# A change to a kernel

A Trainium2 kernel in raw Bass. Each change is traced through the code before it is run; then its result is given, and at the end why.

## The inputs

From the reference program:

~~~python
kernel_name = 'mk_flamingo_gated_d2_seqx_r4_a4b20e'
~~~

The reference program's inputs, by name, type and shape:

~~~text
x: float32 [16, 256, 256]
ctx_1024: float32 [16, 256, 256]
itok_BxSx2_0_63: int32 [16, 256, 2]
mask_Bx1xSxS2_ik1: int32 [16, 1, 256, 256]
g_xattn: float32 [2]
g_ffn: float32 [2]
L0_xattn_Wq: float32 [256, 256]
L0_xattn_bq: float32 [256]
L0_xattn_Wk: float32 [256, 256]
L0_xattn_bk: float32 [256]
L0_xattn_Wv: float32 [256, 256]
L0_xattn_bv: float32 [256]
L0_xattn_Wp: float32 [256, 256]
L0_xattn_bp: float32 [256]
L0_ffn_gate_w: float32 [8, 256]
L0_ffn_gate_bias: float32 [8]
L0_ffn_w1: float32 [8, 512, 256]
L0_ffn_w2: float32 [8, 256, 512]
L0_ffn_w3: float32 [8, 512, 256]
L0_ffn_sw1: float32 [512, 256]
L0_ffn_sw2: float32 [256, 512]
L0_ffn_sw3: float32 [512, 256]
L1_xattn_W_q: float32 [256, 1024]
L1_xattn_b_q: float32 [1024]
L1_xattn_W_k: float32 [256, 1024]
L1_xattn_b_k: float32 [1024]
L1_xattn_W_v: float32 [256, 1024]
L1_xattn_b_v: float32 [1024]
L1_xattn_W_o: float32 [1024, 256]
L1_xattn_b_o: float32 [256]
L1_ffn_clip_x: float32 [1]
L1_ffn_clip_down: float32 [1]
L1_ffn_w_gate: float32 [704, 256]
L1_ffn_w_up: float32 [704, 256]
L1_ffn_w_down: float32 [256, 704]
~~~

## The kernel

This version passes the check below. Parts that the changes do not touch are left out, as marked.

~~~python
import concourse.bass as bass
from concourse import mybir
from contextlib import ExitStack
import math
import numpy as np
F32 = mybir.dt.float32
F16 = mybir.dt.float16
BF16 = mybir.dt.bfloat16
I32 = mybir.dt.int32
U32 = mybir.dt.uint32
ACT = mybir.ActivationFunctionType
ALU = mybir.AluOpType
AX = mybir.AxisListType
B, S, D = 16, 256, 256
P = 128
TILES = B * S // P
KD = D // P
H = 16
EPS = 1e-5
ROUND = 1.5 * 2.0 ** 23
class Counter:
    def __init__(self, sem, per, start=1):
        self.sem, self.per, self.start = sem, per, start
    def wait(self, eng, b, k):
        eng.wait_ge(self.sem, b * self.per + k + self.start)
class Chain:
    def __init__(self, sem, per):
        self.sem, self.per = sem, per
# ... lines 29 to 40 left out
    def sb(self, name, shape, dt=F32):
        return self.ctx.enter_context(self.nc.sbuf_tensor(f"{self.tag}_{name}", shape, dt))
    def ps(self, name, shape, dt=F32):
        return self.ctx.enter_context(self.nc.psum_tensor(f"{self.tag}_{name}", shape, dt))
    def sem(self, name):
        sem = self.nc.alloc_semaphore(f"{self.tag}_{name}")
        Scope.taken.append(sem)
        return sem
    def counter(self, name, per, start=1):
        sig = Counter(self.sem(name), per, start)
        if start:
            self.nc.sync.sem_inc(sig.sem, start)
        return sig
    def chain(self, name, per):
        return Chain(self.sem(name), per)
def end_of_part(nc):
    nc.clear_and_free_semaphores(list(Scope.taken))
    Scope.taken.clear()
    nc.all_engine_barrier()
def three_products(nc, out, a_hi, a_lo, b_hi, b_lo, chunks):
    n = 0
    last = None
# ... lines 63 to 67 left out
def setup_phase(nc, ctx, X, x_d, itok_d, g_x_d, g_f_d, consts):
# ... lines 69 to 82 left out
    inv = (1.0 / (np.float32(100.0) ** (np.arange(0, 8, 2, dtype=np.float32) / np.float32(8)))).astype(np.float32)
# ... lines 84 to 86 left out
    with nc.Block() as block:
        @block.sync
        def _(sp):
            sp.dma_start(pos_i[:], itok_d.rearrange("(t p) c -> p t c", p=P)).then_inc(pos_in, 16)
            sp.dma_start(graw[:, 0:2], g_x_d.partition_broadcast(P)).then_inc(g_in, 16)
            sp.dma_start(graw[:, 2:4], g_f_d.partition_broadcast(P)).then_inc(g_in, 16)
            sp.dma_start(X[:], x_d.rearrange("(t p) d -> p t d", p=P)).then_inc(x_in, 16)
            sp.wait_ge(x_in, 16)
# ... lines 95 to 113 left out
        def _(dve):
# ... lines 115 to 132 left out
            nc.vector.tensor_scalar(mag[:], mag[:], -1.0, math.pi / 2, ALU.mult, ALU.add).then_inc(reduced, 1)
# ... lines 134 to 145 left out
        def _(act):
            act.wait_ge(g_in, 32)
            nc.scalar.activation(gates[:], graw[:], ACT.Tanh)
            act.wait_ge(reduced, 1)
            nc.scalar.activation(sn[:], red[:], ACT.Sin).then_inc(sin_ready, 1)
            nc.scalar.activation(cs[:], mag[:], ACT.Sin).then_inc(sin_ready, 1)
def tile_stats(nc, X, st, t):
    return nc.vector.bn_stats(st[:, bass.ds(t, 1), :].rearrange("p a s -> p (a s)"), X[:, bass.ds(t, 1), :].rearrange("p a d -> p (a d)"))
def layernorm_stats(nc, ctx, tag, X, st, mean, rstd, whole=False):
# ... lines 155 to 188 left out
        def _(act):
            act.wait_ge(var_ready, 1)
            nc.scalar.activation(t[:], v[:], ACT.Sqrt).then_inc(root_ready, 1)
def load_split(nc, ctx, tag, jobs, width, beside=None):
# ... lines 193 to 197 left out
    with nc.Block() as block:
        @block.sync
        def _(sp):
            for n, (src, hi, lo) in enumerate(jobs):
                if n >= NS:
                    sp.wait_ge(lo_ready, n - NS + 1)
                sp.dma_start(stage[n % NS][:, 0:width].rearrange("p (a b) -> p a b", a=src.shape[1]), src)\
                    .then_inc(loaded[n % NS], 16)
        @block.scalar
        def _(act):
            for n, (src, hi, lo) in enumerate(jobs):
                act.wait_ge(loaded[n % NS], 16 * (n // NS + 1))
                nc.scalar.activation(hi, stage[n % NS][:], ACT.Copy).then_inc(hi_ready, 1)
        @block.vector
        def _(dve):
            for n, (src, hi, lo) in enumerate(jobs):
                dve.wait_ge(hi_ready, n + 1)
                nc.vector.tensor_tensor(lo, stage[n % NS][:], hi, ALU.subtract).then_inc(lo_ready, 1)
                if beside:
                    beside[1](dve, n, len(jobs))
        if beside:
            @block.gpsimd
            def _(pool):
                beside[0](pool)
# ... lines 222 to 229 left out
def pipeline(eng, front, back):
# ... lines 231 to 237 left out
    with eng.Fori(0, B // 2 - 1) as i:
# ... lines 239 to 243 left out
def attention0(nc, ctx, X, mean, rstd, ctxT_d, w_d, bias_d, consts):
# ... lines 245 to 248 left out
    bias = s.sb("bias", [P, 4, D])
# ... lines 250 to 287 left out
    k_raw, q_raw, v_ready = s.counter("k_raw", 1), s.counter("q_raw", 1), s.counter("v_ready", 1)
    stack_ready = s.counter("stack_ready", 3)
    k32_ready, k16_ready = s.counter("k32_ready", 4), s.counter("k16_ready", 4)
    q16_ready, q32_ready = s.counter("q16_ready", 2), s.counter("q32_ready", 4)
    s_full, s_max = s.counter("s_full", 16), s.counter("s_max", 16)
    t_full, p_ready = s.counter("t_full", 16), s.counter("p_ready", 16)
    pv_full, pv_out = s.counter("pv_full", 4), s.counter("pv_out", 4)
# ... lines 295 to 302 stand in the diff
                      *([{t: [scores(2 * k, 2 * k + 2)]} for k, t in enumerate(SC)] if scores else []), {LAST: [last]}, {AHEAD: ahead})
    def back_order(st, pv, lag, end):
        return spread(TURNS, *([{t: [lambda p2=p2: st(p2)]} for p2, t in enumerate(ST)] if st else []),
                      *([{t + lag: [lambda g=g: pv(g)]} for g, t in enumerate(PV)] if pv else []), *[{t: [do]} for t, do in zip(END, end)])
    with nc.Block() as block:
        @block.sync
        def _(sp):
            for i, n in enumerate("qkvp"):
                sp.dma_start(bias[:, i, :], bias_d[n].partition_broadcast(P)).then_inc(consts_in, 16)
            src = ctxT_d.rearrange("(k p) t -> p k t", p=P)
            with sp.Fori(0, B) as b:
                ctx_lo.wait(sp, b, 0)
                sp.dma_start(ctxin[:], src[:, :, bass.ts(b, S)]).then_inc(ctx_in.sem, 16)
        @block.gpsimd
        def _(pool):
            zeroed = [Qst, Kst, Qst16, *Vst, Q16[0], Q16[1]]
            for t in zeroed:
                nc.gpsimd.memset(t[:], 0.0).then_inc(cleared, 1)
            pool.wait_ge(cleared, len(zeroed))
            for t in Vst:
                nc.gpsimd.memset(t[:, :, :, dh:dh + 1], 1.0).then_inc(cleared, 1)
            nc.gpsimd.memset(Kst[:, :, :, MROW:MROW + 1], 1.0).then_inc(cleared, 1)
            with pool.Fori(0, B) as b:
                ctx_hi.wait(pool, b, 1)
                nc.gpsimd.tensor_tensor(cl[:], ctxin[:], ch[:], ALU.subtract).then_inc(ctx_lo.sem, 1)
# ... lines 328 to 437 left out
        def _(act):
            act.wait_ge(cleared, CLEARED)
            act.wait_ge(keys_cleared, 4)
            def context_high(b, first):
# ... lines 442 to 444 left out
                nc.scalar.activation(ch[:], ctxin[:], ACT.Copy).then_inc(ctx_hi.sem, 1)
            def ahead(b):
                return [lambda: context_high(b + 1, False)] if not isinstance(b, int) or b < B - 1 else []
            def front(b, par):
                def inputs():
                    f_full.wait(act, b, 1)
                    nc.scalar.activation(xh[:].rearrange("p k t -> p (k t)"), pF[0][:], ACT.Copy).then_inc(x_hi.sem, 1)
# ... lines 452 to 458 left out
                def q32_copies():
                    for q in range(4):
                        f_full.wait(act, b, 11 + q)
                        nc.scalar.activation(Q32[par][:, 2 * q:2 * q + 2, :].rearrange("p a t -> p (a t)"), Q32_BANKS[q],
                                             ACT.Copy).then_inc(q32_ready.sem, 1)
                return front_order([inputs, none, k_copies], None, q32_copies, ahead(b))
            def back(b, par):
                def exps(p2):
                    pv_full.wait(act, b, max(p2 // 2 - 1, 0))
                    for h in (2 * p2, 2 * p2 + 1):
                        t_full.wait(act, b, h + 1)
                        nc.scalar.activation(PT[h % 8][:], pT[h % 2][:], ACT.Exp, scale=float(dh) ** -0.5).then_inc(p_ready.sem, 1)
                def finish():
                    g_full.wait(act, b, 3)
                    nc.scalar.activation(oh[:].rearrange("p k t -> p (k t)"), pG[:], ACT.Copy).then_inc(o_hi.sem, 1)
# ... lines 474 to 477 left out
        def _(dve):
# ... lines 479 to 494 left out
            def front(b, par):
# ... lines 496 to 511 left out
                def inputs():
                    front_steps.begin(b)
                    x_hi.wait(dve, b, 1)
                    nc.vector.tensor_tensor(xl[:].rearrange("p k t -> p (k t)"), pF[0][:], xh[:].rearrange("p k t -> p (k t)"),
                                            ALU.subtract).then_inc(x_lo.sem, 1)
                    f_full.wait(dve, b, 2)
                    nc.vector.tensor_tensor(raw[:], pF[1][:].rearrange("p (t d) -> p t d", t=2),
                                            bias[:, 1:2, :].broadcast_to([P, 2, D]), ALU.add).then_inc(k_raw.sem, 1)
# ... lines 520 to 524 left out
                def inputs_rest():
                    f_full.wait(dve, b, 3)
                    nc.vector.tensor_tensor(Vst[par][:, :, :, 0:dh], pF[0][:].rearrange("p (t h d) -> p t h d", t=2, h=H),
                                            bias[:, 2:3, :].rearrange("p a (h d) -> p a h d", h=H).broadcast_to([P, 2, H, dh]), ALU.add).then_inc(v_ready.sem, 1)
                    f_full.wait(dve, b, 4)
                    stack_ready.wait(dve, b, 1)
                    nc.vector.tensor_tensor(raw[:], pF[1][:].rearrange("p (t d) -> p t d", t=2),
                                            bias[:, 0:1, :].broadcast_to([P, 2, D]), ALU.add).then_inc(q_raw.sem, 1)
# ... lines 533 to 555 left out
                def maxima(k0, k1):
                    def go():
                        for k in range(k0, k1):
                            s_full.wait(dve, b, k + 1)
                            nc.vector.reduce_max(M[:, k % 2, k - k % 2:k - k % 2 + 2], pS[k % 2][:], AX.X).then_inc(s_max.sem, 1)
# ... lines 561 to 565 left out
            def back(b, par):
# ... lines 567 to 579 left out
                def low():
                    o_hi.wait(dve, b, 1)
                    nc.vector.tensor_tensor(ol[:].rearrange("p k t -> p (k t)"), pG[:], oh[:].rearrange("p k t -> p (k t)"),
                                            ALU.subtract).then_inc(o_lo.sem, 1)
# ... lines 584 to 595 left out
def attention1(nc, ctx, X, mean, rstd, ctxT_d, mask_d, maskT_d, w_d, bias_d, consts, combine):
# ... lines 597 to 624 left out
    V = [s.sb(f"V{i}", [P, 2, INNER]) for i in range(2)]
# ... lines 626 to 657 left out
    ST, PV = (1, 2, 4, 6, 8, 10, 12, 13), (3, 5, 7, 9, 11, 12, 13, 14)
    KEYS, VALUES, QUERIES = (0, 1, 2, 3), (3, 4, 5, 6), (6, 7, 8, 9)
    def front_order(first, keys, values, queries, scores, last, more={}):
# ... lines 661 to 664 left out
    with nc.Block() as block:
        @block.sync
        def _(sp):
            sp.dma_start(bqk[:, 0, :], bias_d["q"]).then_inc(consts_in, 16)
            sp.dma_start(bqk[:, 1, :], bias_d["k"]).then_inc(consts_in, 16)
            sp.dma_start(bv[:], bias_d["v"].partition_broadcast(P)).then_inc(consts_in, 16)
            sp.dma_start(bo[:], bias_d["o"].partition_broadcast(P)).then_inc(consts_in, 16)
            src = ctxT_d.rearrange("(k p) t -> p k t", p=P)
            mq = mask_d.rearrange("(t p) k -> p t k", p=P)
            mk = maskT_d.rearrange("(t p) q -> p t q", p=P)
            with sp.Fori(0, B) as b:
                ctx_lo.wait(sp, b, 0)
                sp.dma_start(ctxin[:], src[:, :, bass.ts(b, S)]).then_inc(ctx_in.sem, 16)
                masks.wait(sp, b, 0)
                sp.dma_start(maskin[:, 0, :, :], mq[:, bass.ds(2 * b, 2), :]).then_inc(mask_in.sem, 16)
                sp.dma_start(maskin[:, 1, :, :], mk[:, bass.ds(2 * b, 2), :]).then_inc(mask_in.sem, 16)
        @block.gpsimd
        def _(pool):
# ... lines 683 to 691 left out
            def context_low(b):
                ctx_hi.wait(pool, b, 1)
                nc.gpsimd.tensor_tensor(cl[:], ctxin[:], ch[:], ALU.subtract).then_inc(ctx_lo.sem, 1)
# ... lines 695 to 698 left out
            def back(b, par):
                def low(p2):
                    o_hi.wait(pool, b, p2 + 1)
                    nc.gpsimd.tensor_tensor(ol[:, p2, :], ON[:, p2 % 2, :], oh[:, p2, :], ALU.subtract).then_inc(o_lo.sem, 1)
# ... lines 703 to 707 left out
        def _(pe):
            pe.wait_ge(cleared, CLEARED)
            pe.wait_ge(keys_cleared, 4)
            def front(b, par):
# ... lines 712 to 732 left out
                def values(n):
                    j, half = n // 2, n % 2
# ... lines 735 to 759 left out
            def back(b, par):
# ... lines 761 to 780 left out
                def project(p2):
                    o_lo.wait(pe, b, p2 + 1)
                    for j in range(2):
                        ts = slice(j * P, (j + 1) * P)
# ... lines 785 to 810 left out
        def _(act):
# ... lines 812 to 814 left out
            def context_high(b, first):
# ... lines 816 to 818 left out
                nc.scalar.activation(ch[:], ctxin[:], ACT.Copy).then_inc(ctx_hi.sem, 1)
            def ahead(b):
                return [lambda: context_high(b + 1, False)] if not isinstance(b, int) or b < B - 1 else []
            def front(b, par):
                def inputs():
                    f_full.wait(act, b, 1)
                    nc.scalar.activation(xh[:].rearrange("p k t -> p (k t)"), pF[0][:], ACT.Copy).then_inc(x_hi.sem, 1)
# ... lines 826 to 863 left out
        def _(dve):
# ... lines 865 to 878 left out
            def front(b, par):
# ... lines 880 to 896 left out
                def values(n):
                    j, half = n // 2, n % 2
# ... lines 899 to 953 left out
def moe_router(nc, ctx, X, mean, rstd, XT, gwh, gwl, rows_d, L, consts):
# ... lines 955 to 957 left out
    pX = [s.ps(f"pX{i}", [P, 2, KD, P], F16) for i in range(2)]
    pL = [s.ps(f"pL{i}", [P, NE]) for i in range(2)]
    xn_ready, hi_ready, lo_ready = s.counter("xn_ready", 1), s.counter("hi_ready", 1), s.counter("lo_ready", 1)
    xt_full, xt_ready, l_full, l_out = s.counter("xt_full", 1), s.counter("xt_ready", 1), s.counter("l_full", 1), s.counter("l_out", 1)
# ... lines 962 to 964 left out
    with nc.Block() as block:
        @block.sync
        def _(sp):
            with sp.Fori(0, TILES // 2) as i:
                for q in range(2):
                    t = 2 * i + q
                    lo_ready.wait(sp, t, 1)
                    sp.dma_start(rows[bass.ds(t, 1), :, :].rearrange("a p d -> (a p) d"), row[q][:].rearrange("p a d -> p (a d)"))\
                        .then_inc(stored[q].sem, 16)
            for q in range(2):
                stored[q].wait(sp, TILES // 2, 0)
        @block.vector
        def _(dve):
# ... lines 978 to 986 left out
            def keep(t, q):
                xt_full.wait(dve, t, 1)
                nc.vector.tensor_copy(XT[:, :, :, bass.ts(t, P)], pX[q][:]).then_inc(xt_ready.sem, 1)
# ... lines 990 to 1002 left out
        def _(act):
            def high(t, q, pair):
                xn_ready.wait(act, t, 1)
                if pair is not None:
                    stored[q].wait(act, pair, 0)
                    xt_full.wait(act, t, -1)
                nc.scalar.activation(row[q][:, 0, :], xn[q][:], ACT.Copy).then_inc(hi_ready.sem, 1)
            def logits(t, q):
                l_full.wait(act, t, 1)
                nc.scalar.activation(L[:, bass.ds(t, 1), :].rearrange("p a e -> p (a e)"), pL[q][:], ACT.Copy).then_inc(l_out.sem, 1)
# ... lines 1013 to 1021 left out
        def _(pe):
            def transposes(t, q, first=False):
# ... lines 1024 to 1029 left out
                last.then_inc(xt_full.sem, 1)
# ... lines 1031 to 1049 left out
def moe_route(nc, ctx, L, gb_d, gates, consts, tok, POS, GW, ETAB):
# ... lines 1051 to 1059 left out
    before, ones = s.sb("before", [P, P], BF16), s.sb("ones", [P, P], BF16)
# ... lines 1061 to 1074 left out
    with nc.Block() as block:
        @block.sync
        def _(sp):
            sp.dma_start(gb[:], gb_d.partition_broadcast(P)).then_inc(gb_in, 16)
        @block.gpsimd
        def _(pool):
            nc.gpsimd.memset(before[:], 0.0).then_inc(iotas, 1)
            nc.gpsimd.memset(ones[:], 1.0).then_inc(iotas, 1)
            nc.gpsimd.iota(eidx_i[:], pattern=[[0, TILES], [1, NE]], base=0, channel_multiplier=0).then_inc(iotas, 1)
            nc.gpsimd.iota(steps_i[:], pattern=[[0, NE], [P, TILES]], base=0, channel_multiplier=0).then_inc(iotas, 1)
            nc.gpsimd.iota(sid_i[:], pattern=[[1, SLOT_TILES]], base=0, channel_multiplier=0).then_inc(iotas, 1)
            nc.gpsimd.iota(tok_i[:], pattern=[[P, TILES]], base=0, channel_multiplier=1).then_inc(iotas, 1)
            pool.wait_ge(iotas, 6)
            nc.gpsimd.affine_select(out=before[:], in_=before[:], compare_op=ALU.is_ge, fill=1.0, base=0,
                                    pattern=[[-1, P]], channel_multiplier=1).then_inc(iotas, 1)
        @block.scalar
        def _(act):
            act.wait_ge(exp_in, 1)
            nc.scalar.activation(sc[:], tmp[:], ACT.Exp).then_inc(exp_out, 1)
        @block.tensor
        def _(pe):
            pe.wait_ge(counts_in, 1)
            nc.tensor.matmul(pC[:, 0:256], before[:], picked[:].rearrange("p t e -> p (t e)"), start=True, stop=True)
            nc.tensor.matmul(pC[:, 256:512], ones[:], picked[:].rearrange("p t e -> p (t e)"), start=True, stop=True)\
                .then_inc(counted, 1)
        @block.vector
        def _(dve):
# ... lines 1102 to 1113 left out
            V.tensor_tensor(tmp[:], L[:], over_e(mx[:]), ALU.subtract).then_inc(exp_in, 1)
# ... lines 1115 to 1133 left out
            V.tensor_tensor(picked[:], oh[0][:], oh[1][:], ALU.add).then_inc(counts_in, 1)
# ... lines 1135 to 1166 left out
def slot_table(nc, ctx, slots_d, tok, POS, IDS, ident):
    s = Scope(nc, ctx, "st")
    NB = 4
# ... lines 1170 to 1182 left out
    def on_pool(pool):
        nc.gpsimd.memset(zero[:], 0.0).then_inc(zero_ready, 1)
        pool.wait_ge(zeroed, 16)
        def scatter(i, first):
            for q in range(NB):
                k, half = q % TOPK, q // TOPK
# ... lines 1189 to 1191 left out
                nc.gpsimd.tensor_copy(idx[q][:], POS[:, k, bass.ds(t, 1)]).then_inc(copied, 1)
                nc.gpsimd.tensor_copy(val[q][:], tok[:, bass.ds(t, 1)]).then_inc(copied, 1)
# ... lines 1194 to 1218 left out
def mlp_phase(nc, ctx, tag, n, X, XT, W1, W3, W2, consts, routed, beside=None):
# ... lines 1220 to 1224 left out
    pY = s.ps("pY", [P, D])
    gate_full, up_full = s.counter("gate_full", 1), s.counter("up_full", 1)
    silu_ready, h_ready = s.counter("silu_ready", 1), s.counter("h_ready", 1)
    ht_full, hh_ready, hl_ready = s.counter("ht_full", 1), s.counter("hh_ready", 1), s.counter("hl_ready", 1)
    y_full, y_out = s.counter("y_full", 1), s.counter("y_out", 1)
    if routed:
# ... lines 1231 to 1235 left out
        pX = s.ps("pX", [P, 2, KD, P], F16)
# ... lines 1237 to 1239 left out
        xt_full, xt_ready = s.counter("xt_full", 1), s.counter("xt_ready", 1)
    with nc.Block() as block:
        if routed:
            @block.gpsimd
            def _(pool):
                def gather(st, q):
                    nc.gpsimd.tensor_copy(idx[q][:], IDS[:, bass.ds(st, 1)]).then_inc(idx_ready.sem, 1)
                    idx_ready.wait(pool, st, 1)
                    nc.gpsimd.nop(nofuse=True)
                    nc.gpsimd.indirect_dma_start(out=xg[q][:].rearrange("p a d -> p (a d)"), out_offset=None, in_=rows_d,
                                                 in_offset=bass.IndirectOffsetOnAxis(ap=idx[q][:], axis=0))\
                        .then_inc(gathered[q].sem, 16)
                for q in range(4):
                    gather(q, q)
                with pool.Fori(1, n // 4) as i:
                    for q in range(4):
                        xt_full.wait(pool, i * 4, q - 3)
                        gather(i * 4 + q, q)
            @block.sync
            def _(sp):
                yv = y_d.rearrange("(s p) d -> s p d", p=P)
                with sp.Fori(0, n // 4) as i:
                    for q in range(4):
                        st = i * 4 + q
                        y_out.wait(sp, st, 1)
                        sp.dma_start(yv[bass.ds(st, 1), :, :].rearrange("a p d -> (a p) d"), yb[q][:]).then_inc(stored[q].sem, 16)
                for q in range(4):
                    stored[q].wait(sp, n // 4, 0)
        if beside:
            @block.sync
            def _(sp):
                beside[0](sp)
            @block.gpsimd
            def _(pool):
                beside[1](pool)
        @block.tensor
        def _(pe):
            def xt_transposes(st, q, it):
# ... lines 1278 to 1282 left out
                last.then_inc(xt_full.sem, 1)
# ... lines 1284 to 1287 left out
            def down(st):
                e = expert(st)
                hl_ready.wait(pe, st, 1)
                y_out.wait(pe, st, 0)
                three_products(nc, pY[:], lambda k: hh[:, k, :], lambda k: hl[:, k, :],
                               lambda k: W2[0][:, e, k, :].rearrange("p a n -> p (a n)"),
                               lambda k: W2[1][:, e, k, :].rearrange("p a n -> p (a n)"), FK).then_inc(y_full.sem, 1)
            def step(st, q, turn, first, last_one):
# ... lines 1296 to 1312 left out
                h_ready.wait(pe, st, 1)
# ... lines 1314 to 1323 left out
        def _(act):
            def step(st, q, turn, first, last_one):
                gate_full.wait(act, st, 1)
                h_ready.wait(act, st, 0)
                nc.scalar.activation(SG[:], pG[:], ACT.Silu).then_inc(silu_ready.sem, 1)
                ht_full.wait(act, st, 1)
                nc.scalar.activation(hh[:].rearrange("p k t -> p (k t)"), pH[:], ACT.Copy).then_inc(hh_ready.sem, 1)
            steps_of(act, n, step)
        @block.vector
        def _(dve):
            def xt_copy(st, q):
                xt_full.wait(dve, st, 1)
                nc.vector.tensor_copy(xt[q % 2][:], pX[:]).then_inc(xt_ready.sem, 1)
            def result(st, q, it):
                y_full.wait(dve, st, 1)
                if routed:
                    stored[q].wait(dve, it, 0)
                    nc.vector.tensor_copy(yb[q][:], pY[:]).then_inc(y_out.sem, 1)
                else:
                    x = X[:, bass.ds(st, 1), :].rearrange("p a d -> p (a d)")
                    nc.vector.scalar_tensor_tensor(x, pY[:], gates[:, 2:3], x, ALU.mult, ALU.add).then_inc(y_out.sem, 1)
            def step(st, q, turn, first, last_one):
# ... lines 1346 to 1354 left out
                nc.vector.tensor_tensor(h[:], SG[:], pU[:], ALU.mult).then_inc(h_ready.sem, 1)
# ... lines 1356 to 1358 left out
                nc.vector.tensor_tensor(hl[:].rearrange("p k t -> p (k t)"), pH[:], hh[:].rearrange("p k t -> p (k t)"),
                                        ALU.subtract).then_inc(hl_ready.sem, 1)
# ... lines 1361 to 1365 left out
            y_out.wait(dve, n, 0)
def moe_combine(nc, ctx, X, st, POS, GW, y_d):
    s = Scope(nc, ctx, "mc")
    NB = 8
# ... lines 1370 to 1374 left out
    added = s.counter("added", NB)
    def on_pool(pool):
        with pool.Fori(0, ROUNDS) as i:
            added.wait(pool, i, 0)
            for q in range(NB):
                nc.gpsimd.tensor_copy(idx[q][:], POS[:, q % TOPK, bass.ds(i * (NB // TOPK) + q // TOPK, 1)]).then_inc(idx_ready, 1)
# ... lines 1381 to 1385 left out
    def on_dve(dve, part, parts):
        with dve.Fori(ROUNDS * part // parts, ROUNDS * (part + 1) // parts) as i:
            for q in range(NB):
# ... lines 1389 to 1391 left out
                added.wait(dve, i, q)
                nc.vector.scalar_tensor_tensor(x, y[q][:], GW[:, q % TOPK, bass.ds(t, 1)], x, ALU.mult, ALU.add).then_inc(added.sem, 1)
                if q % TOPK == TOPK - 1:
                    added.wait(dve, i, q + 1)
# ... lines 1396 to 1425 left out
IT = -(-I1 // P)
LASTROWS = I1 - (IT - 1) * P
BLK = 512
QMAX = 127.0
def quant_weights(nc, ctx, wg_d, wu_d, wd_d, WG, WU, WD, sg, su, WDS, consts):
# ... lines 1431 to 1444 left out
    with nc.Block() as block:
        @block.sync
        def _(sp):
            for n, src in ((0, wg_d), (1, wu_d)):
                sp.dma_start(nat[n][:, 0:IT - 1, :], src[0:(IT - 1) * P, :].rearrange("(m p) d -> p m d", p=P)).then_inc(loaded, 16)
                sp.wait_ge(padded, n + 1)
                sp.dma_start(nat[n][0:LASTROWS, IT - 1, :], src[(IT - 1) * P:I1, :]).then_inc(loaded, 16)
            sp.dma_start(natd[:], wd_d.rearrange("(k p) i -> p k i", p=P)).then_inc(loaded, 16)
        @block.gpsimd
        def _(pool):
            for n in range(2):
                nc.gpsimd.memset(nat[n][:, IT - 1, :], 1.0).then_inc(padded, 1)
            nc.gpsimd.memset(ones[:], 1.0).then_inc(padded, 1)
        @block.vector
        def _(dve):
# ... lines 1460 to 1463 left out
            for src, m, r, sc, dst, cols in ((nat[0], mx[0], rv[0], sg, q[0], IT), (nat[1], mx[1], rv[1], su, q[1], IT),
# ... lines 1465 to 1468 left out
                for i in range(cols):
                    ch.link(dve, V.tensor_scalar(src[:, i, :], src[:, i, :], r[:, i:i + 1], QMAX, ALU.mult, ALU.min))
                ch.link(dve, V.tensor_scalar(src[:], src[:], -QMAX - 1.0, ROUND, ALU.max, ALU.add))
                V.tensor_scalar(dst[:], src[:], ROUND, None, ALU.subtract).then_inc(ready, 1)
# ... lines 1473 to 1477 left out
        def _(pe):
            n = 0
            for w in range(2):
                pe.wait_ge(ready, w + 1)
                for m0 in (0, 4):
                    pe.wait_ge(out, max(n - 1, 0))
                    for m in range(m0, min(m0 + 4, IT)):
# ... lines 1485 to 1500 left out
        def _(act):
            n = 0
            for W in (WG, WU):
                for m0 in (0, 4):
                    w = min(4, IT - m0)
                    act.wait_ge(full, n + 1)
                    nc.scalar.activation(W[:, :, m0 * P:(m0 + w) * P], pW[n % 2][:, :, 0:w * P], ACT.Copy).then_inc(out, 1)
                    n += 1
            for m0 in (0, 3):
                act.wait_ge(full, n + 1)
                for m in range(m0, m0 + 3):
                    rows = min(P, I1 - m * P)
                    last = nc.scalar.activation(WD[0:rows, m, :].rearrange("p (k n) -> p k n", k=KD),
                                                pW[n % 2][0:rows, :, (m - m0) * P:(m - m0 + 1) * P], ACT.Copy)
# ... lines 1515 to 1517 left out
            nc.scalar.activation(WDS[:], pD[:], ACT.Copy)
def ffn1(nc, ctx, X, mean, rstd, w_d, clip_d, out_d, consts):
    ident, ident16, identb, gates = consts[0], consts[1], consts[2], consts[7]
    s = Scope(nc, ctx, "f1")
    WG, WU = s.sb("WG", [P, KD, IT * P], BF16), s.sb("WU", [P, KD, IT * P], BF16)
    WD = s.sb("WD", [P, IT, D], BF16)
    sg, su = s.sb("sg", [P, IT]), s.sb("su", [P, IT])
    WDS = s.sb("WDS", [P, D])
    with ExitStack() as c2:
        quant_weights(nc, c2, w_d["g"], w_d["u"], w_d["d"], WG, WU, WD, sg, su, WDS, consts)
    NBLK = B * S // BLK
    TB = BLK // P
    XQT = s.sb("XQT", [P, KD, B * S], BF16)
    clip = s.sb("clip", [P, 2])
# ... lines 1532 to 1537 stand in the diff
        col_ready, row_full, top_ready, all_full, st = (s.sem(f"{name}{x}") for x in ("col", "rowf", "topr", "allf", "st"))
        def on_pe(pe):
            pe.wait_ge(col_ready, 1)
            nc.tensor.transpose(pR[:], col, ident[:]).then_inc(row_full, 1)
            pe.wait_ge(top_ready, 1)
            nc.tensor.matmul(pB[:], ones[:], top[:], start=True, stop=True).then_inc(all_full, 1)
        def on_dve(dve, scale_done):
            ch = Chain(st, 0)
            ch.begin(0)
            dve.wait_ge(row_full, 1)
            nc.vector.reduce_max(top[:], pR[:], AX.X).then_inc(top_ready, 1)
            dve.wait_ge(all_full, 1)
            ch.link(dve, nc.vector.tensor_tensor(scale[:, which:which + 1], pB[:], sig[:, which:which + 1], ALU.mult))
            ch.link(dve, nc.vector.tensor_scalar(scale[:, which:which + 1], scale[:, which:which + 1], 1.0 / QMAX, None, ALU.mult))
            nc.vector.reciprocal(inv[:, which:which + 1], scale[:, which:which + 1]).then_inc(scale_done, 1)
        return col_ready, on_pe, on_dve
    with ExitStack() as c2:
        s2 = Scope(nc, c2, "f2")
        XN = s2.sb("XN", [P, TILES, D])
        mx, mcol = s2.sb("mx", [P, TILES]), s2.sb("mcol", [P, 1])
# ... lines 1558 to 1564 stand in the diff
        col_ready, scale_pe, scale_dve = scale_steps("a", 0, mcol[:])
        s.ctx = keep
        with nc.Block() as block:
            @block.sync
            def _(sp):
                sp.dma_start(clip[:, 0:1], clip_d[0].partition_broadcast(P)).then_inc(clip_in, 16)
# ... lines 1571 to 1598 stand in the diff
                dve.wait_ge(sig_done, 1)
                V.reciprocal(sig[:], sig[:]).then_inc(sig_done, 1)
# ... lines 1601 to 1614 stand in the diff
                        n = i * 2 + q
                        q_ready.wait(pe, n, 1)
                        xt_out.wait(pe, i * 2, 0)
                        for t in range(TB):
                            for k in range(KD):
# ... lines 1620 to 1626 stand in the diff
        sgx, sux = s2.sb("sgx", [P, IT]), s2.sb("sux", [P, IT])
        pG = [s2.ps(f"pG{i}", [P, BLK]) for i in range(2)]
# ... lines 1629 to 1635 stand in the diff
                nc.gpsimd.memset(HT[64:P, :, IT - 1, :], 0.0).then_inc(cleared, 1)
            @block.tensor
            def _(pe):
                with pe.Fori(0, NBLK) as n:
                    for m in range(IT):
                        for bank, W, full, free in ((pG, WG, g_full, silu), (pU, WU, u_full, h_ready)):
                            free.wait(pe, n, max(m - 1, 0))
                            for k in range(KD):
                                last = nc.tensor.matmul(bank[m % 2][:], W[:, k, m * P:(m + 1) * P], XQT[:, k, bass.ts(n, BLK)],
                                                        start=(k == 0), stop=(k == KD - 1))
                            last.then_inc(full.sem, 1)
            @block.scalar
            def _(act):
                act.wait_ge(scales, 2)
                with act.Fori(0, NBLK) as n:
                    for m in range(IT):
                        rows = min(P, I1 - m * P)
                        g_full.wait(act, n, m + 1)
                        h_ready.wait(act, n, max(m - 1, 0))
                        nc.scalar.activation(SG[m % 2][0:rows, :], pG[m % 2][0:rows, :], ACT.Silu, scale=sgx[0:rows, m:m + 1]).then_inc(silu.sem, 1)
            @block.vector
            def _(dve):
                V = nc.vector
                V.tensor_scalar(sgx[:], sg[:], scale[:, 0:1], None, ALU.mult).then_inc(scales, 1)
# ... lines 1660 to 1665 stand in the diff
                        u_full.wait(dve, n, m + 1)
# ... lines 1667 to 1685 stand in the diff
        col_ready, scale_pe, scale_dve = scale_steps("b", 1, hcol[:])
        s.ctx = keep
        with nc.Block() as block:
            @block.vector
            def _(dve):
                V = nc.vector
                dve.sem_inc(col_ready, 1)
                scale_dve(dve, scale_done)
# ... lines 1694 to 1727 stand in the diff
                with pe.Fori(0, NBLK // 2) as i:
                    for q in range(2):
# ... lines 1730 to 1736 stand in the diff
                                    rows = min(P, I1 - m * P)
                                    last = nc.tensor.matmul(pY[half][:, j, :], HQ[q][0:rows, m, t * P:(t + 1) * P], WD[0:rows, m, :],
                                                            start=(m == 0), stop=(m == IT - 1))
                            last.then_inc(y_full.sem, 1)
            @block.sync
# ... lines 1742 to 1748 stand in the diff
    with ExitStack() as ctx:
        s = Scope(nc, ctx, "g")
        X = s.sb("X", [P, TILES, D])
        consts = (s.sb("ident", [P, P]), s.sb("ident16", [P, P], F16), s.sb("identb", [P, P], BF16), s.sb("is0", [P, 1]),
                  s.sb("not0", [P, 1]), s.sb("cosT", [P, TILES, H]), s.sb("sinT", [P, TILES, H]), s.sb("gates", [P, 4]))
        POS, GW = s.sb("POS", [P, TOPK, TILES], U32), s.sb("GW", [P, TOPK, TILES])
        st, mean, rstd = s.sb("st", [P, TILES, 6]), s.sb("mean", [P, TILES]), s.sb("rstd", [P, TILES])
        with ExitStack() as c2:
            setup_phase(nc, c2, X, x_d, itok_d, g_x_d, g_f_d, consts)
        with ExitStack() as c2:
            layernorm_stats(nc, c2, "l0", X, st, mean, rstd, whole=True)
        with ExitStack() as c2:
            attention0(nc, c2, X, mean, rstd, ctxT_d, w0, b0, consts)
        end_of_part(nc)
        with ExitStack() as c2:
            layernorm_stats(nc, c2, "l1", X, st, mean, rstd, whole=True)
        with ExitStack() as c2:
            moe(nc, c2, X, mean, rstd, wm, gate_w_d, gate_b_d, consts, scratch, POS, GW)
        end_of_part(nc)
        with ExitStack() as c2:
            attention1(nc, c2, X, mean, rstd, ctxT_d, mask_d, maskT_d, w1, b1, consts, (st, POS, GW, scratch[2]))
        end_of_part(nc)
        with ExitStack() as c2:
            layernorm_stats(nc, c2, "l3", X, st, mean, rstd, whole=True)
        with ExitStack() as c2:
            ffn1(nc, c2, X, mean, rstd, wf, clip_d, out_d, consts)
def kernel(**inputs):
# ... lines 1776 to 1807 left out
    return r.results[0]["out"].reshape(B, S, D)
~~~

## The check

Each version is built for the chip and then run in the instruction-level simulator with its race detector on. The run must end, and the outputs must be finite and agree with the reference within bounds. A version can fail by a data race, a semaphore race, a deadlock, NaN or inf, wrong values, a read of memory that it has not written, or a refusal by the build. The simulator fills memory that was never written with NaN and refuses most reads of bytes that still belong to an earlier tile.

## Change 1, to the kernel above

~~~diff
--- before.py
+++ after.py
@@ -295,8 +295,8 @@
     g_full = s.counter("g_full", 4)
     o_ready, o_hi, o_lo, x_done = s.counter("o_ready", 2), s.counter("o_hi", 1), s.counter("o_lo", 1), s.counter("x_done", 1)
     front_steps, back_steps = s.chain("front_steps", 3), s.chain("back_steps", 3)
-    FRONT, SC, LAST = (0, 1, 3, 4), (5, 6, 7, 8, 9, 10, 11, 12), 13
-    ST, PV, END = (0, 1, 2, 3, 4, 6, 8, 9), (2, 4, 7, 10), (11, 12, 13)
+    FRONT, SC, LAST = (0, 1, 2, 4), (5, 6, 7, 8, 9, 10, 11, 12), 13
+    ST, PV, END = (0, 1, 2, 3, 4, 5, 7, 9), (2, 4, 6, 10), (11, 12, 13)
     TURNS, AHEAD = 14, 7
     def front_order(steps, scores, last, ahead=[]):
         return spread(TURNS, *[{t: [do]} for t, do in zip(FRONT, steps)],
@@ -1532,6 +1532,7 @@
     sig = s.sb("sig", [P, 2])
     scale, inv = s.sb("scale", [P, 2]), s.sb("inv", [P, 2])
     ones = s.sb("ones", [1, P])
+    rounder = s.sb("rounder", [P, 1])
     def scale_steps(name, which, col):
         row, top = s.sb(f"{name}row", [1, P]), s.sb(f"{name}top", [1, 1])
         pR, pB = s.ps(f"{name}pR", [1, P]), s.ps(f"{name}pB", [P, 1])
@@ -1558,7 +1559,7 @@
         Q = [s2.sb(f"Q{i}", [P, TB, D], BF16) for i in range(2)]
         pX = [s2.ps(f"pX{i}", [P, KD, BLK], BF16) for i in range(2)]
         clip_in, xn_done, m_done, sig_in, sig_out, sig_done = (s2.sem(x) for x in ("clip_in", "xn_done", "m_done", "sig_in", "sig_out", "sig_done"))
-        scale_done, ones_ready, rounded = s2.sem("scale_done"), s2.sem("ones_ready"), s2.counter("rounded", 2)
+        scale_done, ones_ready, rounded, capped = s2.sem("scale_done"), s2.sem("ones_ready"), s2.counter("rounded", 1), s2.counter("capped", 1)
         q_ready, xt_full, xt_out = s2.counter("q_ready", 1), s2.counter("xt_full", 1), s2.counter("xt_out", 1)
         keep = s.ctx
         s.ctx = c2
@@ -1571,28 +1572,38 @@
                 sp.dma_start(clip[:, 1:2], clip_d[1].partition_broadcast(P)).then_inc(clip_in, 16)
             @block.gpsimd
             def _(pool):
+                nc.gpsimd.memset(rounder[:], ROUND).then_inc(ones_ready, 1)
                 nc.gpsimd.memset(ones[:], 1.0).then_inc(ones_ready, 1)
             @block.scalar
             def _(act):
                 act.wait_ge(clip_in, 32)
                 nc.scalar.activation(sig[:], clip[:], ACT.Exp, scale=-1.0).then_inc(sig_out, 1)
-                with act.Fori(0, NBLK // 2) as i:
+                act.wait_ge(scale_done, 1)
+                act.wait_ge(ones_ready, 2)
+                def round_block(n):
+                    xv = XN[:, bass.ts(n, TB), :].rearrange("p t d -> p (t d)")
+                    nc.scalar.activation(xv, xv, ACT.Identity, bias=rounder[:], scale=inv[:, 0:1]).then_inc(rounded.sem, 1)
+                def keep(n, q):
+                    xt_full.wait(act, n, 1)
+                    nc.scalar.activation(XQT[:, :, bass.ts(n, BLK)], pX[q][:], ACT.Copy).then_inc(xt_out.sem, 1)
+                round_block(0)
+                with act.Fori(0, NBLK // 2 - 1) as i:
                     for q in range(2):
-                        n = i * 2 + q
-                        rounded.wait(act, n, 2)
-                        xt_full.wait(act, i * 2, 0)
-                        nc.scalar.activation(Q[q][:].rearrange("p t d -> p (t d)"),
-                                             XN[:, bass.ts(n, TB), :].rearrange("p t d -> p (t d)"), ACT.Copy, bias=-ROUND)\
-                            .then_inc(q_ready.sem, 1)
-                        xt_full.wait(act, n, 1)
-                        nc.scalar.activation(XQT[:, :, bass.ts(n, BLK)], pX[q][:], ACT.Copy).then_inc(xt_out.sem, 1)
+                        round_block(i * 2 + q + 1)
+                        keep(i * 2 + q, q)
+                round_block(NBLK - 1)
+                keep(NBLK - 2, 0)
+                keep(NBLK - 1, 1)
             @block.vector
             def _(dve):
                 V = nc.vector
-                with dve.Fori(0, TILES) as t:
-                    V.tensor_scalar(XN[:, bass.ds(t, 1), :].rearrange("p a d -> p (a d)"), X[:, bass.ds(t, 1), :].rearrange("p a d -> p (a d)"),
-                                    mean[:, bass.ds(t, 1)], rstd[:, bass.ds(t, 1)], ALU.subtract, ALU.mult).then_inc(xn_done, 1)
-                dve.wait_ge(xn_done, TILES)
+                with dve.Fori(0, TILES // 4) as i:
+                    for u in range(4):
+                        t = i * 4 + u
+                        last = V.tensor_scalar(XN[:, bass.ds(t, 1), :].rearrange("p a d -> p (a d)"), X[:, bass.ds(t, 1), :].rearrange("p a d -> p (a d)"),
+                                               mean[:, bass.ds(t, 1)], rstd[:, bass.ds(t, 1)], ALU.subtract, ALU.mult)
+                    last.then_inc(xn_done, 1)
+                dve.wait_ge(xn_done, TILES // 4)
                 V.tensor_reduce(mcol[:], XN[:].rearrange("p t d -> p (t d)"), AX.X, ALU.max, apply_absolute_value=True).then_inc(col_ready, 1)
                 dve.wait_ge(sig_out, 1)
                 V.tensor_scalar(sig[:], sig[:], 1.0, None, ALU.add).then_inc(sig_done, 1)
@@ -1601,14 +1612,19 @@
                 dve.wait_ge(sig_done, 2)
                 scale_dve(dve, scale_done)
                 dve.wait_ge(scale_done, 1)
-                with dve.Fori(0, NBLK) as n:
-                    xv = XN[:, bass.ts(n, TB), :].rearrange("p t d -> p (t d)")
-                    V.tensor_scalar(xv, xv, inv[:, 0:1], QMAX, ALU.mult, ALU.min).then_inc(rounded.sem, 1)
-                    rounded.wait(dve, n, 1)
-                    V.tensor_scalar(xv, xv, -QMAX - 1.0, ROUND, ALU.max, ALU.add).then_inc(rounded.sem, 1)
+                with dve.Fori(0, NBLK // 2) as i:
+                    for q in range(2):
+                        n = i * 2 + q
+                        rounded.wait(dve, n, 1)
+                        xt_full.wait(dve, i * 2, 0)
+                        qv = Q[q][:].rearrange("p t d -> p (t d)")
+                        V.tensor_scalar(qv, XN[:, bass.ts(n, TB), :].rearrange("p t d -> p (t d)"), ROUND, QMAX, ALU.subtract, ALU.min)\
+                            .then_inc(capped.sem, 1)
+                        capped.wait(dve, n, 1)
+                        V.tensor_scalar(qv, qv, -QMAX - 1.0, None, ALU.max).then_inc(q_ready.sem, 1)
             @block.tensor
             def _(pe):
-                pe.wait_ge(ones_ready, 1)
+                pe.wait_ge(ones_ready, 2)
                 scale_pe(pe)
                 with pe.Fori(0, NBLK // 2) as i:
                     for q in range(2):
@@ -1620,7 +1636,7 @@
                                 last = nc.tensor.transpose(pX[q][:, k, t * P:(t + 1) * P], Q[q][:, t, k * P:(k + 1) * P], identb[:])
                         last.then_inc(xt_full.sem, 1)
     HT = s.sb("HT", [P, NBLK, IT, BLK])
-    hmx, hcol = s.sb("hmx", [P, NBLK]), s.sb("hcol", [P, 1])
+    hmx, hcol = s.sb("hmx", [P, NBLK, IT]), s.sb("hcol", [P, 1])
     with ExitStack() as c2:
         s2 = Scope(nc, c2, "f3")
         SG = [s2.sb(f"SG{i}", [P, BLK]) for i in range(2)]
@@ -1629,7 +1645,7 @@
         pU = [s2.ps(f"pU{i}", [P, BLK]) for i in range(2)]
         scales, cleared = s2.sem("scales"), s2.sem("cleared")
         g_full, u_full = s2.counter("g_full", IT), s2.counter("u_full", IT)
-        silu, h_ready, maxed = s2.counter("silu", IT), s2.counter("h_ready", IT), s2.counter("maxed", 1)
+        silu, h_ready, maxed = s2.counter("silu", IT), s2.counter("h_ready", IT), s2.counter("maxed", IT)
         with nc.Block() as block:
             @block.gpsimd
             def _(pool):
@@ -1660,6 +1676,10 @@
                 V.tensor_scalar(sux[:], su[:], scale[:, 0:1], None, ALU.mult).then_inc(scales, 1)
                 dve.wait_ge(scales, 2)
                 dve.wait_ge(cleared, 1)
+                def largest(n, m):
+                    h_ready.wait(dve, n, m + 1)
+                    V.tensor_reduce(hmx[:, bass.ds(n, 1), m], HT[:, bass.ds(n, 1), m, :].rearrange("p a t -> p (a t)"), AX.X, ALU.max,
+                                    apply_absolute_value=True).then_inc(maxed.sem, 1)
                 with dve.Fori(0, NBLK) as n:
                     for m in range(IT):
                         rows = min(P, I1 - m * P)
@@ -1667,19 +1687,19 @@
                         silu.wait(dve, n, m + 1)
                         V.scalar_tensor_tensor(HT[0:rows, bass.ds(n, 1), m, :].rearrange("p a t -> p (a t)"), pU[m % 2][0:rows, :],
                                                sux[0:rows, m:m + 1], SG[m % 2][0:rows, :], ALU.mult, ALU.mult).then_inc(h_ready.sem, 1)
-                    h_ready.wait(dve, n, IT)
-                    V.tensor_reduce(hmx[:, bass.ds(n, 1)], HT[:, bass.ds(n, 1), :, :].rearrange("p a m t -> p (a m t)"), AX.X, ALU.max,
-                                    apply_absolute_value=True).then_inc(maxed.sem, 1)
+                        if m:
+                            largest(n, m - 1)
+                    largest(n, IT - 1)
                 maxed.wait(dve, NBLK, 0)
-                V.reduce_max(hcol[:], hmx[:], AX.X)
+                V.tensor_reduce(hcol[:], hmx[:].rearrange("p n m -> p (n m)"), AX.X, ALU.max)
     with ExitStack() as c2:
         s2 = Scope(nc, c2, "f4")
         row_scale = s2.sb("row_scale", [P, D])
         HQ = [s2.sb(f"HQ{i}", [P, IT, BLK], BF16) for i in range(2)]
-        y = s2.sb("y", [P, 2, D])
+        y = [s2.sb(f"y{i}", [P, 2, D]) for i in range(2)]
         pY = [s2.ps(f"pY{i}", [P, 2, D]) for i in range(2)]
-        scale_done, row_ready, rounded = s2.sem("scale_done"), s2.sem("row_ready"), s2.counter("rounded", 2)
-        hq_ready, y_full, scaled, y_out = s2.counter("hq_ready", 1), s2.counter("y_full", 2), s2.counter("scaled", 2), s2.counter("y_out", 2)
+        scale_done, row_ready, rounded, capped = s2.sem("scale_done"), s2.sem("row_ready"), s2.counter("rounded", 1), s2.counter("capped", 1)
+        hq_ready, y_full, scaled, added = s2.counter("hq_ready", 1), s2.counter("y_full", 2), s2.counter("scaled", 2), s2.counter("added", 2)
         stored = s2.sem("stored")
         keep = s.ctx
         s.ctx = c2
@@ -1694,34 +1714,43 @@
                 dve.wait_ge(scale_done, 1)
                 V.tensor_scalar(row_scale[:], WDS[:], scale[:, 1:2], gates[:, 3:4], ALU.mult, ALU.mult).then_inc(row_ready, 1)
                 dve.wait_ge(row_ready, 1)
-                def round_block(n):
-                    hv = HT[:, bass.ds(n, 1), :, :].rearrange("p a m t -> p (a m t)")
-                    V.tensor_scalar(hv, hv, inv[:, 1:2], QMAX, ALU.mult, ALU.min).then_inc(rounded.sem, 1)
+                def round_block(n, q):
+                    hq = HQ[q][:].rearrange("p m t -> p (m t)")
                     rounded.wait(dve, n, 1)
-                    V.tensor_scalar(hv, hv, -QMAX - 1.0, ROUND, ALU.max, ALU.add).then_inc(rounded.sem, 1)
-                def results(n):
+                    if not isinstance(n, int):
+                        y_full.wait(dve, n, -2)
+                    V.tensor_scalar(hq, HT[:, bass.ds(n, 1), :, :].rearrange("p a m t -> p (a m t)"), ROUND, QMAX, ALU.subtract, ALU.min)\
+                        .then_inc(capped.sem, 1)
+                    capped.wait(dve, n, 1)
+                    V.tensor_scalar(hq, hq, -QMAX - 1.0, None, ALU.max).then_inc(hq_ready.sem, 1)
+                def results(n, first=False):
                     for half in range(2):
                         y_full.wait(dve, n, half + 1)
-                        y_out.wait(dve, n, half)
-                        V.tensor_tensor(y[:], pY[half][:], row_scale[:].unsqueeze(1).broadcast_to([P, 2, D]), ALU.mult)\
+                        if not first:
+                            added.wait(dve, n, half - 1)
+                        V.tensor_tensor(y[half][:], pY[half][:], row_scale[:].unsqueeze(1).broadcast_to([P, 2, D]), ALU.mult)\
                             .then_inc(scaled.sem, 1)
-                        scaled.wait(dve, n, half + 1)
+                round_block(0, 0)
+                round_block(1, 1)
+                results(0, True)
+                with dve.Fori(0, NBLK // 2 - 1) as i:
+                    for q in range(2):
+                        round_block(i * 2 + 2 + q, q)
+                        results(i * 2 + 1 + q)
+                results(NBLK - 1)
+            @block.gpsimd
+            def _(pool):
+                with pool.Fori(0, NBLK) as n:
+                    for half in range(2):
+                        scaled.wait(pool, n, half + 1)
                         x = X[:, bass.ds(n * 4 + 2 * half, 2), :].rearrange("p t d -> p (t d)")
-                        V.tensor_tensor(x, x, y[:].rearrange("p t d -> p (t d)"), ALU.add).then_inc(y_out.sem, 1)
-                round_block(0)
-                with dve.Fori(0, NBLK - 1) as n:
-                    round_block(n + 1)
-                    results(n)
-                results(NBLK - 1)
+                        nc.gpsimd.tensor_tensor(x, x, y[half][:].rearrange("p t d -> p (t d)"), ALU.add).then_inc(added.sem, 1)
             @block.scalar
             def _(act):
-                with act.Fori(0, NBLK // 2) as i:
-                    for q in range(2):
-                        n = i * 2 + q
-                        rounded.wait(act, n, 2)
-                        y_full.wait(act, i * 2, 0)
-                        nc.scalar.activation(HQ[q][:].rearrange("p m t -> p (m t)"), HT[:, bass.ds(n, 1), :, :].rearrange("p a m t -> p (a m t)"),
-                                             ACT.Copy, bias=-ROUND).then_inc(hq_ready.sem, 1)
+                act.wait_ge(scale_done, 1)
+                with act.Fori(0, NBLK) as n:
+                    hv = HT[:, bass.ds(n, 1), :, :].rearrange("p a m t -> p (a m t)")
+                    nc.scalar.activation(hv, hv, ACT.Identity, bias=rounder[:], scale=inv[:, 1:2]).then_inc(rounded.sem, 1)
             @block.tensor
             def _(pe):
                 scale_pe(pe)
@@ -1730,7 +1759,7 @@
                         n = i * 2 + q
                         hq_ready.wait(pe, n, 1)
                         for half in range(2):
-                            y_out.wait(pe, n, 0)
+                            scaled.wait(pe, n, 0)
                             for j in range(2):
                                 t = 2 * half + j
                                 for m in range(IT):
@@ -1742,7 +1771,7 @@
             def _(sp):
                 ov = out_d.rearrange("(t p) d -> p t d", p=P)
                 with sp.Fori(0, NBLK) as n:
-                    y_out.wait(sp, n, 2)
+                    added.wait(sp, n, 2)
                     sp.dma_start(ov[:, bass.ds(n * 4, 4), :], X[:, bass.ds(n * 4, 4), :]).then_inc(stored, 16)
                 sp.wait_ge(stored, 16 * NBLK)
 def network(nc, out_d, scratch, x_d, ctxT_d, itok_d, mask_d, maskT_d, g_x_d, g_f_d, w0, b0, wm, gate_w_d, gate_b_d, w1, b1, wf, clip_d):
~~~

### Trace

1. The hunks, in diff order.
   - attention0: `FRONT` index 2 moves from turn 3 to 2. `ST` entries 5 and 6 move from 6, 8 to 5, 7. `PV` entry 2 moves from 7 to 6.
   - ffn1: new `rounder` [P,1].
   - f2: `rounded` becomes per 1 and `capped` is added. ACT rounds XN, DVE clamps into `Q`, and `xn_done` counts once per four tiles.
   - f2 PE: waits `ones_ready` 2.
   - f3: `hmx` becomes [P,8,IT], `maxed` per IT, with one reduction per m.
   - f4: two `y` tiles, `y_out` replaced by `scaled`/`added`. ACT rounds HT, DVE clamps into `HQ`, Pool adds into X, SP waits `added`.

2. Attention0 turns. `exps(p2)` waits `pv_full` at `max(p2 // 2 - 1, 0)`. For p2=4 that is 1 group, and group 0 is at turn 2 while p2=4 is at turn 4. For p2=6 it is 2 groups, and group 1 is at turn 4 while p2=6 is now at turn 7. Group 2 needs pairs 4 and 5, now at turns 4 and 5, and it runs at 6 plus lag. Group 3 at 10 follows pair 7 at 9. Does any engine get a different order from the others? All use the same tuples through `front_order` and `back_order`, and each sequence stays increasing. `FRONT[2]`=2 stays between 1 and 4. The PE bodies and `spread` are left out, so front/back bank sharing cannot be checked; the printed lines show no cycle.

3. f2 constants. Pool writes `rounder` then `ones`, each incrementing `ones_ready`. ACT and PE both wait for 2, the full count, so neither can see only one tile. `rounder` comes from the outer scope and survives to f4, which is needed there. `inv[:, 0:1]` is written by the reciprocal that increments `scale_done`, and ACT waits for it.

4. f2 normalization. 8 trips of 4 tiles; only the fourth increments `xn_done`, and DVE waits 8. Do the first three tiles of the last group count as finished? The Trainium skill's PSUM page states that the VectorE queue is strict FIFO, and the DVE page says the next op does not start until the pipe empties. The reader waits on the semaphore of the later instruction, so it is not an unsynchronised read-after-write.

5. f2 in-place rounding. `activation(xv, xv, Identity, bias=rounder, scale=inv)` writes XN after `scale_done`. DVE's reduction read of XN precedes that through `col_ready`, PE, `top_ready` and `all_full`. Per-partition scale and bias are legal for ScalarE. Rounding at 1.5·2^23 yields integers; clamping after rounding gives the same as clamping before, since 127 and -128 are integers.
   Does the bf16 intermediate in `Q` lose anything? `min 127` comes first; the remaining values are integers, exact down to -256, and anything lower stays below -128 after rounding and is clamped by `max`. Values stay exact.

6. f2 counts, NBLK=8. ACT: block 0, then trips i=0..2 do blocks 2i+1 and 2i+2 with keeps 2i and 2i+1, then block 7, keep 6, keep 7. All 8 of each occur. DVE at n waits `rounded` ≥ n+2, which is the value after block n. `xt_full.wait(dve, i*2, 0)` is 2i+1: transposes through block 2i-1. At i=1 this is 3, so `Q[0]` of block 0 and `Q[1]` of block 1 are both released. `capped` ≥ n+2 separates the two clamps. PE waits `xt_out` ≥ 2i+1, keeps through 2i-1, freeing both `pX` banks.
   Hang? keep(2i) needs transposes of 2i, which need rounding 2i, already issued. At the end keep(7) needs rounding 7, issued before it. No cycle.
   The nested `def keep` is local to the ACT function, so the outer `s.ctx = keep` still takes the saved context.

7. f3. `largest(n, m)` waits `h_ready` at n·IT+m+2, exactly the product (n,m) written. For the last m, rows 0:64 come from the product and 64:P from the Pool memset, guarded by `cleared`. This needs I1 to end on 64 rows; the constant is not printed but the memset is untouched. Output is [P,1] from [P,512], with a distinct `hmx` cell each time. The final wait is 8·IT+1, after all 8·IT increments. The final reduction covers all written cells, so no NaN arises.

8. f4 space: HT 98304 B, X 32768 B, XQT 16384 B, HQ 12288 B, weights about 10 KiB, y 4096 B and small tables total near 178 KiB, well below 208 KiB. The PSUM tiles are unchanged.

9. f4 DVE. Rounds 0 and 1, results 0; trip i rounds 2i+2+q and does results 2i+1+q; then results 7. Rounds 2..7 and results 1..6 occur once. Reuse of `HQ[q]`: `y_full.wait(dve, n, -2)` is 2n-1, and block n-2 second half makes it 2(n-2)+3 = 2n-1. That closes the overwrite.
   Reuse of `y[half]`: `added.wait(dve, n, half - 1)` is 2n+half; the add of (n-1, half) makes it 2(n-1)+half+2, the same. The first results skip it on fresh tiles.

10. f4 PE and Pool. PE waits `scaled` ≥ 2n+1: both `pY` halves of block n-1 have been read. Pool waits `scaled` ≥ 2n+half+2 before reading `y[half]`; its operands are SBUF, so the no-PSUM rule holds. SP waits `added` ≥ 2n+3, both adds of block n. X is no longer touched by DVE here. The removed `y_out` waits on DVE and PE are thus each replaced.
    Hang? hq of block n+1 is made before results(n), and results(n) needs only PE block n, which needs scaled n-1. The chain advances.

11. f4 start increments. `rounded` starts at 1 by an SP `sem_inc`, while ACT increments it after only `scale_done`. Formerly DVE waited on `rounded` between its two increments; now no incrementer waits on it. Could a late start increment mislead DVE? It would only delay the wait: n+2 then needs one more ACT block, never fewer. Data safety holds. Whether Block entry orders the two is not printed, and the Trainium skill does not say; a strict semaphore check is the remaining exposure.

12. Operand check of f4 rounding: ACT runs in place on [P, 6·512] of HT, with `rounder` and `inv[:, 1:2]` live. Padding zeros become ROUND, then 0.

13. Weighing. No certain fault was found. The riskiest new access is DVE overwriting `HQ[q]` while PE may read it, closed by `y_full.wait(dve, n, -2)`. Residual doubts are the start increment of `rounded` and the hidden attention0 bodies, the former being met as a semaphore race and the latter as a deadlock. The forecast is a pass.

Verdict before the run: it passes the check (chance of passing: 80 in 100).

### Result

The version failed with a semaphore race.

~~~text
SemaphoreRace: DVE (I-11515) waits for semaphore $137 f4_rounded >= 2, which can be met by SP (I-11493) (incremented it to 1), Activation (I-11656) (incremented it to 2) and also by Activation (I-11656) (incremented it to 2), Activation (I-11656) (incremented it to 3), Activation (I-11656) (incremented it to 4), Activation (I-11656) (incremented it to 5), Activation (I-11656) (incremented it to 6), Activation (I-11656) (incremented it to 7), Activation (I-11656) (incremented it to 8), Activation (I-11656) (incremented it to 9): on hardware the wait may pass after either.
~~~

## Trying a fix

Step 11 raised the unordered start increment but judged it harmless. DVE's first wait needs f4_rounded >= 2: SP's start plus Activation's first increment, or two of Activation's eight increments while SP's is still missing. The change set this off by letting ACT increment `rounded` after only `scale_done`. The same slip stands twice more. DVE raises `hq_ready` for blocks 0 and 1 without a `y_full` wait, and PE waits for 2. Pool raises `added` twice for block 0, and DVE's `results(1)` waits for 2. A repair must order all SP starts before these increments. `added` is the last counter created, so ACT waiting for its start, before its first rounding, orders every start before ACT and, through `rounded` and `scaled`, before DVE and Pool.

~~~diff
--- before.py
+++ after.py
@@ -1749,4 +1749,5 @@
             def _(act):
                 act.wait_ge(scale_done, 1)
+                added.wait(act, 0, 0)
                 with act.Fori(0, NBLK) as n:
                     hv = HT[:, bass.ds(n, 1), :, :].rearrange("p a m t -> p (a m t)")
~~~

The new wait is for `added` >= 1. Pool cannot meet it first: its add needs `scaled`, then DVE's rounded block, then ACT's rounding, which follows this wait. Only SP's start counts, so no cycle arises. Later increments of `rounded`, `hq_ready` and `added` then follow both SP's start and the increments counted. No space or count changes. What remains is a value fault or an ordering in left-out lines, which seems modest. Chance of passing: 88 in 100.

The patched version passed the check.

The run confirms that the one wait closes every race the check met; the patched version was not run on a chip. It cures the fault: SP's starts now really precede ACT's increments, and nothing of the change is undone. The try says that step 11 judged the unordered start harmless; the step did so for the data only and left a strict semaphore check as an exposure. Nor must a repair order all of SP's starts: for each counter it is enough that the increments not counted come after that counter's own start and the other counted increments, or after the wait. No run isolated the `hq_ready` and `added` races. In f2 the same order rests on `act.wait_ge(clip_in, 32)`, since SP issues those DMAs after its starts.

## Why change 1 failed

For a wait for at least a count, an increment that the wait did not count is safe when it is ordered after the wait or after the increments that were counted. ACT's second increment was ordered after ACT's first but not after SP's start, so it met neither condition.

Before the change DVE waited for 2 after one increment of its own, so only SP could supply the other.

On a chip this wait looks harmless, by the code's arithmetic. Without the start, n+2 means one ACT block more than needed.

The trace in hindsight. Step 11 found the place. Its "It would only delay the wait" settles data safety, but the check also fails a version by a semaphore race. The step named that exposure, and step 13 repeated it; what was wrong was the forecast of a pass. The step even saw that "now no incrementer waits on it". Listing the sums that reach 2 would have shown the second source.

Steps 9 and 10 checked reuse but not the other start increments of f4. Formerly `y_full.wait(act, i * 2, 0)`, threshold 1, held ACT before it raised `hq_ready`, and `y_out.wait(dve, n, half)`, threshold 1 at first, held DVE before it raised `y_out`. Both guards left with the change, so step 10's "thus each replaced" holds for the reuse of buffers but not for the order of the starts. Whether the checker would report either counter alone was not run.

Step 4 leaned on the pipe emptying, although the Trainium skill's VectorE page warns that this is not a visibility fence. Its conclusion was not refuted: the reader waits on the semaphore of the last instruction of each group, and the patched version passes the check with those lines. The attention0 deadlock doubt in step 13 was unfounded under the check: those turns pass unchanged.

To carry over. When a counter has a start increment from one engine and further increments from another, list every sum that reaches the waited value. For a wait for at least a count, an increment that the wait does not count is safe when it is ordered after the wait, or after all the increments that it counts, the start included. If it is ordered after neither, this check can report a semaphore race even when the data is safe.
